# A change to a kernel

A Trainium2 kernel in raw Bass. Each change is traced through the code before it is run; then its result is given, and at the end why.

## The kernel

This version passes the check below. Parts that the changes do not touch are left out, as marked.

~~~python
from contextlib import ExitStack
import concourse.bass as bass
from concourse import mybir
F32 = mybir.dt.float32
I32 = mybir.dt.int32
ALU = mybir.AluOpType
ACT = mybir.ActivationFunctionType
AX = mybir.AxisListType.X
P = 128
LANES = 4
GROW, GROW_STEPS = (3.4445, -4.7750, 2.0315), 11
POLISH, POLISH_STEPS = (1.875, -1.25, 0.375), 3
POLAR_STEPS = GROW_STEPS + POLISH_STEPS
def adaln_block(nc, x, W_up, W_v, W_proj, identity, W_scan_raw, gate_w, w1, w2, c, wmod, out):
    B, T, C = x.shape
    E, _, F = w1.shape
    J = T // P
    HD = C // LANES
    KEYS = LANES - 1
    FC = F // P
    SCALE = float(HD) ** -0.5
    LEVELS = T.bit_length() - 1
    SPLIT = 2
    STEPS_BESIDE, STEPS_AFTER = 3, 2
    assert C == P and J == 8
    SLOTS = 2 * J
    PAIRS = B // 2
    BLOCKS = 2 * SLOTS + E - 1
    MOST = 2 * P * J // P
    CHUNK = 8
    CHUNKS = -(-BLOCKS // CHUNK)
    ZERO_ROWS = 13
    assert BLOCKS % ZERO_ROWS == 0
    order = [(b, n) for pair in range(0, B, 2) for n in range(LEVELS) for b in (pair, pair + 1)]
    SA, CA, GA, SB, CB, GB = range(6)
    with ExitStack() as ctx:
        def sb(name, shape, dt=F32):
            return ctx.enter_context(nc.sbuf_tensor(name, shape, dt))
        def ps(name, shape):
            return ctx.enter_context(nc.psum_tensor(name, shape, F32))
        def sem(name):
            return ctx.enter_context(nc.semaphore(name))
# ... lines 43 to 59 left out
        before = sb("before", [P, E, E])
# ... lines 61 to 69 left out
        q_sb = sb("q_sb", [P, B, J, C])
        v_sb = sb("v_sb", [P, B, J, C])
        left = sb("left", [P, 2, J, C])
# ... lines 73 to 80 left out
        score = sb("score", [P, 2, J, LANES, KEYS])
        low = sb("low", [P, 2, J, LANES])
        shifted = sb("shifted", [P, 2, J, LANES, LANES])
# ... lines 84 to 88 left out
        z_sq = both
        ms = sb("ms", [P, 2, J, LANES])
        arg = sb("arg", [P, 2, J, LANES])
        ln_arg = sb("ln_arg", [P, 2, J, LANES])
        guess = sb("guess", [P, 2, J, LANES])
        newton = sb("newton", [P, 2, J, LANES])
        root = sb("root", [P, 2, J, LANES])
# ... lines 96 to 127 left out
        row = sb("row", [P, PAIRS, 2, SLOTS], I32)
# ... lines 129 to 135 left out
        sorted_h = [nc.dram_tensor(f"sorted_h{i}", (BLOCKS * P, C), F32).ap() for i in range(PAIRS)]
        sorted_y = [nc.dram_tensor(f"sorted_y{i}", (BLOCKS * P, C), F32).ap() for i in range(PAIRS)]
# ... lines 138 to 157 left out
        hid_t_full, hid_t_ready, y_full, y_ready = (
            sem("hid_t_full"), sem("hid_t_ready"), sem("y_full"), sem("y_ready"))
        zeros_ready, zeroed = sem("zeros_ready"), sem("zeroed")
        rows_in, rows_out = [sem("rows_in0"), sem("rows_in1")], [sem("rows_out0"), sem("rows_out1")]
        scattered = [sem(f"scattered{i}") for i in range(PAIRS)]
        gathered = [sem(f"gathered{b}") for b in range(B)]
        centred_ready, sq_ready, var_ready, var_ln, var_exp, h_ready = (
            sem("centred_ready"), sem("sq_ready"), sem("var_ready"), sem("var_ln"), sem("var_exp"), sem("h_ready"))
        left_in = [sem("left_in0"), sem("left_in1")]
        keys_ready, both_ready, pool_prod, own_prod = (
            sem("keys_ready"), sem("both_ready"), sem("pool_prod"), sem("own_prod"))
        summed, terms_ready, pool_sum = sem("summed"), sem("terms_ready"), sem("pool_sum")
        shifted_ready, expo_ready, z_ready, zsq_ready = (
            sem("shifted_ready"), sem("expo_ready"), sem("z_ready"), sem("zsq_ready"))
        arg_ready, guess_ready, scaled_ready, state_ready = (
            sem("arg_ready"), sem("guess_ready"), sem("scaled_ready"), sem("state_ready"))
        qv_ready, lead_ready, route_exp, chosen_ready, place_ready = (
            sem("qv_ready"), sem("lead_ready"), sem("route_exp"), sem("chosen_ready"), sem("place_ready"))
        final_ready, stored = sem("final_ready"), sem("stored")
        dve_done, act_done, pool_done = sem("dve_done"), sem("act_done"), sem("pool_done")
        T_EARLY, V_EARLY = 3, 2
        t_use, v_use = {}, {}
        for b in range(B):
            t_use["h", b], t_use["v", b] = 2 * len(t_use) + T_EARLY, 2 * len(t_use) + T_EARLY + 2
            v_use["q", b] = len(v_use) + V_EARLY
        beside = {}
        def put(position, *item):
            beside.setdefault(position, []).append(item)
        for pair in range(PAIRS):
            b0, b1 = 2 * pair, 2 * pair + 1
# ... lines 188 to 200 left out
            put(at + 4, "gate", b0)
            put(at + 4, "inverse_root", b1)
            put(at + 4, "modulate", b1)
            put(at + 4, "rank", b0)
            put(at + 5, "route_exp", b0)
            put(at + 5, "gate", b1)
            put(at + 5, "weigh", b0)
            put(at + 5, "rank", b1)
            put(at + 6, "route_exp", b1)
            put(at + 6, "weigh", b1)
            put(at + 7, "count", pair)
            put(at + 7, "place", pair)
            for k in range(4):
                put(at + 7 + k, "scatter", pair, k)
            put(at + 12, "load", pair * CHUNKS)
            put(at + 12, "load", pair * CHUNKS + 1)
        steps = [(pair, i) for pair in range(PAIRS) for i in range(BLOCKS + 3)]
        last_stage = len(order) - 1
        position = 2 * LEVELS + 12
        for i in range(BLOCKS + 3):
            put(position, "step", 0, i)
            if i % (STEPS_BESIDE if position <= last_stage else STEPS_AFTER) == (
                    STEPS_BESIDE if position <= last_stage else STEPS_AFTER) - 1:
                position += 1
        last = 2 * LEVELS * PAIRS + 12
        for i in range(BLOCKS + 3):
            put(last, "step", 1, i)
        for pair in range(PAIRS):
            for b in (2 * pair, 2 * pair + 1):
                put(last + 1 + b, "gather", b)
                put(last + 1 + b, "final", b)
        positions = max(beside) + 1
        h_users = [(("h", b), ("q", b)) for b in range(B)]
        for n in range(positions):
            if n < len(order):
                t_use[order[n]], v_use[order[n]] = 2 * len(t_use) + T_EARLY, len(v_use) + V_EARLY
            for kind, *of in beside.get(n, ()):
                if kind == "proj":
                    t_use["qv", of[0]], v_use["proj", of[0]] = 2 * len(t_use) + T_EARLY, len(v_use) + V_EARLY
                    h_users.append((("qv", of[0]), ("proj", of[0])))
                if kind == "gate":
                    t_use["h2", of[0]], v_use["gate", of[0]] = 2 * len(t_use) + T_EARLY, len(v_use) + V_EARLY
                    h_users.append((("h2", of[0]), ("gate", of[0])))
                if kind == "count":
                    v_use["count", of[0]] = len(v_use) + V_EARLY
        def run_beside(n, does):
            for kind, *of in beside.get(n, ()):
                if kind in does:
                    does[kind](*of)
        def centre_step(b):
            return 3 * b if b else 0
        def variance_step(b):
            return 3 * b + 1 if b else 1
        def scale_step(b):
            return 3 * b + 2 if b else 2
        def transpose_step(b):
            return 3 * b + 4
        def left_dmas(level):
            return 3 if (1 << level) < J else 2
        def left_count(b, level):
            earlier = [n for (bb, n) in order[:order.index((b, level)) + 1] if bb % 2 == b % 2]
            return 16 * sum(left_dmas(n) for n in earlier)
        block = ctx.enter_context(nc.Block())
        @block.sync
        def _(sp):
            sp.dma_start(scan_raw[:], W_scan_raw).then_inc(polar_in, 16)
            sp.dma_start(wmod_sb, wmod).then_inc(mod_in, 16)
            for b in range(B):
                sp.dma_start(x_sb[:, b], x[b].rearrange("(p j) c -> p j c", j=J)).then_inc(x_in, 16)
            sp.dma_start(w1_sb[:], w1.rearrange("e c f -> c e f")).then_inc(experts_in, 16)
            sp.dma_start(w2_sb[:], w2.rearrange("e (k p) c -> p e k c", p=P)).then_inc(experts_in, 16)
            sp.wait_ge(zeros_ready, 1)
            for pair in range(PAIRS):
                for a in range(BLOCKS // ZERO_ROWS):
                    sp.dma_start(sorted_h[pair].rearrange("(p a) c -> p (a c)", p=P)
                                 [:, a * ZERO_ROWS * C:(a + 1) * ZERO_ROWS * C], zeros).then_inc(zeroed, 16)
            sp.wait_ge(ident_ready, 1)
            for n, (b, level) in enumerate(order):
                d = 1 << level
                if level == 0:
                    sp.wait_ge(v_free, v_use["q", b] + 1)
                    if b >= 2:
                        sp.wait_ge(state_ready, order.index((b - 2, LEVELS - 1)) + 1)
                else:
                    sp.wait_ge(state_ready, order.index((b, level - 1)) + 1)
                dst, src = left[:, b % 2], q_sb[:, b]
                if d < J:
                    sp.dma_start(dst[:, d:J], src[:, 0:J - d]).then_inc(left_in[b % 2], 16)
                    sp.dma_start(dst[1:P, 0:d], src[0:P - 1, J - d:J]).then_inc(left_in[b % 2], 16)
                    sp.dma_start(dst[0:1, 0:d], ident[0:1, 0:d]).then_inc(left_in[b % 2], 16)
                else:
                    a = d // J
                    sp.dma_start(dst[a:P], src[0:P - a]).then_inc(left_in[b % 2], 16)
                    sp.dma_start(dst[0:a], ident[0:a]).then_inc(left_in[b % 2], 16)
            for b in range(B):
                sp.wait_ge(final_ready, b + 1)
                sp.dma_start(out[b].rearrange("(p j) c -> p j c", j=J), x_sb[:, b]).then_inc(stored, 16)
            sp.wait_ge(stored, 16 * B)
        @block.gpsimd
        def _(pool):
            nc.gpsimd.memset(eye[:], 0.0).then_inc(pool_done, 1)
            nc.gpsimd.memset(before[:], 0.0).then_inc(pool_done, 1)
            pool.wait_ge(pool_done, 2)
            nc.gpsimd.affine_select(out=eye[:], in_=eye[:], compare_op=ALU.not_equal, fill=1.0, base=0,
                                    pattern=[[-1, P]], channel_multiplier=1).then_inc(consts, 1)
            nc.gpsimd.affine_select(out=before[:], in_=before[:], compare_op=ALU.is_ge, fill=1.0, base=0,
                                    pattern=[[-1, E], [1, E]], channel_multiplier=0).then_inc(consts, 1)
            nc.gpsimd.memset(zeros, 0.0).then_inc(zeros_ready, 1)
            nc.gpsimd.memset(upper[:], 0.0).then_inc(pool_done, 1)
            pool.wait_ge(pool_done, 3)
            nc.gpsimd.affine_select(out=upper[:], in_=upper[:], compare_op=ALU.is_ge, fill=1.0, base=0,
                                    pattern=[[-1, P]], channel_multiplier=1).then_inc(consts, 1)
            nc.gpsimd.iota(many_i[:], [[P, MOST]], base=0, channel_multiplier=0).then_inc(consts, 1)
            nc.gpsimd.iota(block_no_i[:], [[1, BLOCKS]], base=0, channel_multiplier=0).then_inc(consts, 1)
            pool.wait_ge(ident_in, 16)
            nc.gpsimd.tensor_copy(ident[:], ident_row[:].rearrange("p (j c) -> p j c", j=1)
                                  .to_broadcast([P // 2, J, C])).then_inc(ident_ready, 1)
            tt = nc.gpsimd.tensor_tensor
            def differences(n):
                b, level = order[n]
                if level == 0:
                    pool.wait_ge(v_free, v_use["q", b] + 1)
                else:
                    pool.wait_ge(state_ready, order.index((b, level - 1)) + 1)
                if n >= 1:
                    pool.wait_ge(own_prod, n)
                    pool.wait_ge(pool_prod, n)
                q4 = q_sb[:, b].rearrange("p j (l d) -> p j l d", l=LANES)
                tt(keys[:], q4[:, :, 1:LANES, :], q4[:, :, 0:1, :].to_broadcast([P, J, KEYS, HD]),
                   ALU.subtract).then_inc(keys_ready, 1)
            def products(n):
                b, level = order[n]
                s = b % 2
                pool.wait_ge(left_in[s], left_count(b, level))
                for half in range(2):
                    at = slice(half * J // 2, (half + 1) * J // 2)
                    tt(both[:, s, at], q_sb[:, b, at], left[:, s, at], ALU.add).then_inc(both_ready, 1)
                pool.wait_ge(keys_ready, n + 1)
                if n >= 1:
                    pool.wait_ge(summed, 2 * n)
                l4 = left[:, s].rearrange("p j (l d) -> p j l d", l=LANES)
                for l in range(SPLIT, LANES):
                    last = tt(prod[:, :, l], l4[:, :, l:l + 1, :].to_broadcast([P, J, KEYS, HD]), keys[:], ALU.mult)
                last.then_inc(pool_prod, 1)
            def add_terms(n):
                s = order[n][0] % 2
                pool.wait_ge(terms_ready, n + 1)
                tt(z[:, s].rearrange("p j (l d) -> p j l d", l=LANES), terms[:, :, :, 0], terms[:, :, :, 1],
                   ALU.add).then_inc(pool_sum, 1)
            def finish(n):
                b, level = order[n]
                s = b % 2
                pool.wait_ge(scaled_ready, n + 1)
                tt(q_sb[:, b], left[:, s], z[:, s], ALU.add).then_inc(state_ready, 1)
            def scatter(pair, part):
                if part == 0:
                    pool.wait_ge(place_ready, pair + 1)
                    pool.wait_ge(zeroed, 16 * PAIRS * (BLOCKS // ZERO_ROWS))
                for k in range(2):
                    for i in range(part * SLOTS // 4, (part + 1) * SLOTS // 4):
                        nc.gpsimd.indirect_dma_start(
                            out=sorted_h[pair], out_offset=bass.IndirectOffsetOnAxis(ap=row[:, pair, k, i:i + 1], axis=0),
                            in_=q_sb[:, 2 * pair + i // J, i % J, :], in_offset=None,
                            bounds_check=BLOCKS * P - 1).then_inc(scattered[pair], 16)
            def gather(b):
                pair = b // 2
                for a in range(2):
                    pool.wait_ge(rows_out[a], 16 * ((CHUNKS * (pair + 1) + 1 - a) // 2))
                for k, dst in ((0, v_sb), (1, q_sb)):
                    for j in range(J):
                        i = (b % 2) * J + j
                        nc.gpsimd.indirect_dma_start(
                            out=dst[:, b, j, :], out_offset=None, in_=sorted_y[pair],
                            in_offset=bass.IndirectOffsetOnAxis(ap=row[:, pair, k, i:i + 1], axis=0),
                            bounds_check=BLOCKS * P - 1).then_inc(gathered[b], 16)
            differences(0)
            products(0)
            differences(1)
            for n in range(positions):
                if n < len(order):
                    add_terms(n)
                    if n + 1 < len(order):
                        products(n + 1)
                    finish(n)
                    if n + 2 < len(order):
                        differences(n + 2)
                run_beside(n, {"scatter": scatter, "gather": gather})
        @block.scalar
        def _(act):
            act.dma_start(ct[:], c.rearrange("b c -> c b"), allow_slow_non_contiguous=True).then_inc(mod_in, 16)
            act.dma_start(w_raw[:, 0], W_up).then_inc(weights_in, 16)
            act.dma_start(w_raw[:, 1], W_v).then_inc(weights_in, 16)
            act.dma_start(w_raw[:, 2], W_proj).then_inc(weights_in, 16)
            act.dma_start(gate[:], gate_w).then_inc(weights_in, 16)
            act.dma_start(ident_row[:], identity.rearrange("(a c) -> a c", a=1)
                          .to_broadcast([P // 2, C])).then_inc(ident_in, 16)
            nc.scalar.preload_act_table_set("natural_log_exp_and_others")
            act.wait_ge(mod_in, 32)
            nc.scalar.activation(ct_e[:], ct[:], ACT.Exp, scale=-1.0).then_inc(silu_exp, 1)
            def modulation_out(b):
                area, full, free = ((ps_t, t_full, t_free), (ps_v, v_full, v_free))[b % 2]
                act.wait_ge(full, b // 2 + 1)
                nc.scalar.activation(mod[:, b].rearrange("p (a m) c -> p a (m c)", a=2),
                                     area[:].rearrange("p (a n) -> p a n", a=2)[:, :, 0:3 * C],
                                     ACT.Copy).then_inc(free, 1)
            def weights_out():
                act.wait_ge(t_full, 3)
                nc.scalar.activation(w_t[:], ps_t[:, 0:3 * P].rearrange("p (n c) -> p n c", n=3),
                                     ACT.Copy).then_inc(t_free, 1)
            def evacuate(dst, key, halves=(0, 1)):
                for half in halves:
                    at = slice(half * 512, (half + 1) * 512)
                    act.wait_ge(t_full, t_use[key] + half + 1)
                    nc.scalar.activation(dst[:, at], ps_t[:, at], ACT.Copy).then_inc(t_free, 1)
            def q_out(b):
                act.wait_ge(v_full, v_use["q", b] + 1)
                nc.scalar.activation(q_sb[:, b].rearrange("p j c -> p (j c)"), ps_v[:], ACT.Copy).then_inc(v_free, 1)
            def v_out(b):
                evacuate(v_sb[:, b].rearrange("p j c -> p (j c)"), ("v", b))
            def squares(k):
                act.wait_ge(centred_ready, k + 1)
                b = k % B
                nc.scalar.activation(q_sb[:, b], v_sb[:, b], ACT.Square, scale=float(C) ** -0.5).then_inc(sq_ready, 1)
            def inverse_root(k):
                act.wait_ge(var_ready, k + 1)
                b = k % B
                nc.scalar.activation(stat[:, b, 2], stat[:, b, 1], ACT.Ln).then_inc(var_ln, 1)
                act.wait_ge(var_ln, k + 1)
                nc.scalar.activation(stat[:, b, 3], stat[:, b, 2], ACT.Exp, scale=-0.5).then_inc(var_exp, 1)
# ... lines 430 to 460 left out
            def root_guess(n):
                s = order[n][0] % 2
                act.wait_ge(arg_ready, n + 1)
                nc.scalar.activation(ln_arg[:, s], arg[:, s], ACT.Ln).then_inc(act_done, 1)
                act.wait_ge(act_done, n + 2)
                nc.scalar.activation(guess[:, s], ln_arg[:, s], ACT.Exp, scale=-0.5).then_inc(guess_ready, 1)
            def square_out(n):
                s = order[n][0] % 2
                act.wait_ge(z_ready, n + 1)
                nc.scalar.activation(z_sq[:, s], z[:, s], ACT.Square, scale=float(HD) ** -0.5).then_inc(zsq_ready, 1)
            def transposed_out(use):
                at = [key for key, _ in h_users].index(use)
                act.wait_ge(v_full, v_use[h_users[at - 1][1]] + 1)
                evacuate(h_t, use)
            def proj(b):
                transposed_out(("qv", b))
                act.wait_ge(v_full, v_use["proj", b] + 1)
                nc.scalar.activation(v_sb[:, b].rearrange("p j c -> p (j c)"), ps_v[:], ACT.Copy).then_inc(v_free, 1)
            def gate_out(b):
                transposed_out(("h2", b))
                act.wait_ge(v_full, v_use["gate", b] + 1)
                nc.scalar.activation(logit[:, b % 2].rearrange("p j e -> p (j e)"), ps_v[:, 0:J * E],
                                     ACT.Copy).then_inc(v_free, 1)
            def exponentials(b):
                act.wait_ge(lead_ready, b + 1)
                nc.scalar.activation(route_e[:, b % 2], logit[:, b % 2], ACT.Exp).then_inc(route_exp, 1)
            def count(pair):
                act.wait_ge(v_full, v_use["count", pair] + 1)
                nc.scalar.activation(counts[:].rearrange("p a n -> p (a n)"), ps_v[:, 0:2 * E * SLOTS],
                                     ACT.Copy).then_inc(v_free, 1)
            def chunk(dram, q):
                first = (q % CHUNKS) * CHUNK
                n = min(CHUNK, BLOCKS - first)
                return (dram[q // CHUNKS][first * P:(first + n) * P].rearrange("(k p) c -> p k c", p=P),
                        rows_sb[:, q % 2, 0:n])
            def load(q):
                if q >= 2:
                    act.wait_ge(rows_out[q % 2], 16 * (q // 2))
                if q % CHUNKS < 2:
                    act.wait_ge(scattered[q // CHUNKS], 16 * 2 * SLOTS)
                src, dst = chunk(sorted_h, q)
                act.dma_start(dst, src).then_inc(rows_in[q % 2], 16)
            def store(q):
                dst, src = chunk(sorted_y, q)
                act.dma_start(dst, src).then_inc(rows_out[q % 2], 16)
            def expert_step(pair, i):
                g = pair * BLOCKS + i
# ... lines 508 to 534 left out
            for n in range(positions):
# ... lines 536 to 538 left out
                if n < len(order):
# ... lines 540 to 545 left out
                    if n >= 1:
                        root_guess(n - 1)
                    act.wait_ge(shifted_ready, n + 1)
                    nc.scalar.activation(expo[:, s], shifted[:, s], ACT.Exp, scale=SCALE).then_inc(expo_ready, 1)
                run_beside(n, {"proj": proj, "squares": lambda b: squares(B + b), "gate": gate_out,
                               "inverse_root": lambda b: inverse_root(B + b), "route_exp": exponentials,
# ... lines 552 to 555 left out
        def _(pe):
            def transposes(src, key, ready=None):
                pe.wait_ge(t_free, t_use[key])
                for half in range(2):
                    if ready is not None:
                        pe.wait_ge(*ready[half])
                    for j in range(half * J // 2, (half + 1) * J // 2):
                        last = nc.tensor.transpose(ps_t[:, j * P:(j + 1) * P], src[:, j], eye[:])
                    last.then_inc(t_full, 1)
            def products(src_t, rhs, key, width, t_key):
                pe.wait_ge(v_free, v_use[key])
                for j in range(J):
                    if j % (J // 2) == 0:
                        pe.wait_ge(t_free, t_use[t_key] + j // (J // 2) + 1)
                    last = nc.tensor.matmul(ps_v[:, j * width:(j + 1) * width], src_t[:, j * P:(j + 1) * P], rhs,
                                            start=True, stop=True)
                last.then_inc(v_full, 1)
            def modulation(b):
                area, full, free = ((ps_t, t_full, t_free), (ps_v, v_full, v_free))[b % 2]
                if b == 0:
                    pe.wait_ge(silu_ready, 1)
                if b >= 2:
                    pe.wait_ge(free, 1)
                for a in range(2):
                    last = nc.tensor.matmul(area[:, a * 512:a * 512 + 3 * C], ct_silu[:, b:b + 1].to_broadcast([P, P]),
                                            wmod_sb[:, a * 3 * C:(a + 1) * 3 * C], start=True, stop=True)
                last.then_inc(full, 1)
            def weights():
                pe.wait_ge(weights_in, 64)
                pe.wait_ge(t_free, 2)
                for n in range(3):
                    last = nc.tensor.transpose(ps_t[:, n * P:(n + 1) * P], w_raw[:, n], eye[:])
                last.then_inc(t_full, 1)
            def qv_piece(b, i):
                if i == 0:
                    pe.wait_ge(v_free, v_use["q", b])
                    pe.wait_ge(t_free, t_use["h", b] + 2)
                if i < 8:
                    area, full = (ps_v, v_full) if i < 4 else (ps_t, t_full)
                    for j in (2 * (i % 4), 2 * (i % 4) + 1):
                        last = nc.tensor.matmul(area[:, j * P:(j + 1) * P], h_t[:, j * P:(j + 1) * P], w_t[:, i // 4],
                                                start=True, stop=True)
                    if i == 3 or i >= 4 and i % 2:
                        last.then_inc(full, 1)
            def beside(k, gap):
                if gap == 2 and k < 2:
# ... lines 602 to 612 left out
            pe.wait_ge(polar_in, 16)
            nc.tensor.matmul(ps_h[:, 0, 0:P], scan_raw[:], scan_raw[:], start=True, stop=True).then_inc(gram_done, 1)
            pe.wait_ge(norm_sum, 1)
            pe.wait_ge(dve_const, 3)
            nc.tensor.matmul(ps_h[:, 1, 0:1], ones[:], norm_in[:], start=True, stop=True).then_inc(norm_total, 1)
            pe.wait_ge(consts, 2)
            nc.tensor.transpose(ps_h[:, 0, P:2 * P], scan_raw[:], eye[:]).then_inc(gram_done, 1)
            for k in range(POLAR_STEPS):
                pe.wait_ge(next_copied, k + 1)
                pe.wait_ge(next_t_copied, k + 1)
                nc.tensor.matmul(ps_h[:, 0, 0:P], polar[:, 0], polar[:, 0], start=True, stop=True).then_inc(gram_done, 1)
                beside(k, 0)
                pe.wait_ge(gram_copied, k + 1)
                nc.tensor.matmul(ps_h[:, 1, 0:P], gram[:], gram[:], start=True, stop=True).then_inc(square_done, 1)
                beside(k, 1)
                pe.wait_ge(poly_ready, k + 1)
                nc.tensor.matmul(ps_y[:, 0, 0:P], polar[:, 1], poly[:], start=True, stop=True)
                nc.tensor.matmul(ps_y[:, 1, 0:P], poly[:], polar[:, 1], start=True, stop=True).then_inc(next_done, 1)
                beside(k, 2)
            for gap in range(9):
                beside(POLAR_STEPS + gap // 3, gap % 3)
            pe.wait_ge(w_scan_ready, 1)
            def proj(b):
                pe.wait_ge(qv_ready, b + 1)
                transposes(q_sb[:, b], ("qv", b))
                products(h_t, w_t[:, 2], ("proj", b), C, ("qv", b))
            def gate_products(b):
                pe.wait_ge(h_ready, B + b + 1)
                transposes(q_sb[:, b], ("h2", b))
                products(h_t, gate[:], ("gate", b), E, ("h2", b))
            def count(pair):
                pe.wait_ge(chosen_ready, 2 * pair + 2)
                pe.wait_ge(v_free, v_use["count", pair])
                each = chosen[:].rearrange("p e i -> p (e i)")
                nc.tensor.matmul(ps_v[:, 0:E * SLOTS], upper[:], each, start=True, stop=True)
                nc.tensor.matmul(ps_v[:, E * SLOTS:2 * E * SLOTS], ones[:], each, start=True,
                                 stop=True).then_inc(v_full, 1)
            def expert(pair, i):
                return nc.tensor.value_load(expert_of[0:1, pair, i:i + 1], min_val=0, max_val=E - 1)
            def expert_step(pair, i):
# ... lines 653 to 664 left out
                if 0 <= i - 1 < BLOCKS:
# ... lines 666 to 669 left out
                    nc.tensor.matmul(ps_h[:, 0], rows_t[:, (g - 1) % 2], w1_sb[:, bass.ds(e, 1), :]
                                     .rearrange("p a f -> p (a f)"), start=True, stop=True).then_inc(hid_full, 1)
                if 0 <= i - 2 < BLOCKS:
                    pe.wait_ge(hid_ready, g - 1)
                    if g >= 3:
                        pe.wait_ge(hid_t_ready, g - 2)
                    for f in range(FC):
                        last = nc.tensor.transpose(ps_h[:, 1, f * P:(f + 1) * P], hid[:, g % 2, f * P:(f + 1) * P],
                                                   eye[:])
                    last.then_inc(hid_t_full, 1)
                if 0 <= i - 3 < BLOCKS:
                    e = expert(pair, i - 3)
# ... lines 682 to 684 left out
                    for f in range(FC):
                        last = nc.tensor.matmul(ps_y[:, 1, 0:C], hid_t[:, (g - 3) % 2, f],
                                                w2_sb[:, bass.ds(e, 1), f, :].rearrange("p a c -> p (a c)"),
                                                start=(f == 0), stop=(f == FC - 1))
                    last.then_inc(y_full, 1)
            for n in range(positions):
                if n < len(order):
# ... lines 692 to 696 left out
        def _(dve):
            count = [0]
            def step(ins):
                ins.then_inc(dve_done, 1)
                count[0] += 1
                return count[0]
            def after(n):
                dve.wait_ge(dve_done, n)
            tt, ts, stt = nc.vector.tensor_tensor, nc.vector.tensor_scalar, nc.vector.scalar_tensor_tensor
            nc.vector.memset(ones[:], 1.0).then_inc(dve_const, 1)
            for l in range(LANES):
                last = nc.vector.memset(lane_sq[:, :, l:l + 1], float((l + 1) ** 2))
            last.then_inc(dve_const, 1)
            dve.wait_ge(consts, 1)
            after(step(ts(eye_grow[:], eye[:], GROW[0], None, ALU.mult)))
            ts(eye_polish[:], eye[:], POLISH[0], None, ALU.mult).then_inc(dve_const, 1)
            nc.vector.memset(none[:], 0.0)
            nc.vector.memset(expert_end[:], 0.0)
# ... lines 715 to 724 left out
            dve.wait_ge(norm_total, 1)
            ts(norm_in[:], ps_h[:, 1, 0:1], 1e-18, None, ALU.max).then_inc(norm_total, 1)
            def rows(b, m):
                return mod[:, b, m:m + 1, :].to_broadcast([P, J, C])
            def per_token(a):
                return a.rearrange("p (j c) -> p j c", c=1).to_broadcast([P, J, C])
            def centre(k, b):
                n = step(nc.vector.tensor_reduce(stat[:, b, 0], x_sb[:, b], AX, ALU.add))
                after(n)
                stt(out=v_sb[:, b], in0=per_token(stat[:, b, 0]), scalar=-1.0 / C, in1=x_sb[:, b], op0=ALU.mult,
                    op1=ALU.add).then_inc(centred_ready, 1)
            def variance(k, b):
                dve.wait_ge(sq_ready, k + 1)
                n = step(nc.vector.tensor_reduce(stat[:, b, 4], q_sb[:, b], AX, ALU.add))
                after(n)
                ts(stat[:, b, 1], stat[:, b, 4], 1e-5, None, ALU.add).then_inc(var_ready, 1)
            def modulate(k, b, scale_row, shift_row):
                dve.wait_ge(var_exp, k + 1)
# ... lines 743 to 752 left out
                after(n)
                tt(q_sb[:, b], v_sb[:, b], rows(b, shift_row), ALU.add).then_inc(h_ready, 1)
            def scale_rows():
                for m in (CA, CB):
                    n = step(ts(mod[:, :, m], mod[:, :, m], 1.0, None, ALU.add))
                after(n)
            def gate_rows():
                for m in (GA, GB):
                    n = step(ts(sign, mod[:, :, m], 0.0, 2.0, ALU.is_ge, ALU.mult))
                    n = step(stt(out=size, in0=mod[:, :, m], scalar=-1.0, in1=mod[:, :, m], op0=ALU.mult, op1=ALU.max))
                    after(n)
                    n = step(ts(size, size, 0.25, None, ALU.max))
                    after(n)
                    n = step(stt(out=mod[:, :, m], in0=sign, scalar=-1.0, in1=size, op0=ALU.add, op1=ALU.mult))
                    after(n)
# ... lines 768 to 797 left out
            gate_rows()
            dve.wait_ge(zeroed, 16 * PAIRS * (BLOCKS // ZERO_ROWS))
            def scores(n):
                b, level = order[n]
                s = b % 2
                dve.wait_ge(keys_ready, n + 1)
                dve.wait_ge(left_in[s], left_count(b, level))
                l4 = left[:, s].rearrange("p j (l d) -> p j l d", l=LANES)
                for l in range(SPLIT):
                    last = tt(prod[:, :, l], l4[:, :, l:l + 1, :].to_broadcast([P, J, KEYS, HD]), keys[:], ALU.mult)
                last.then_inc(own_prod, 1)
            def join(n):
                s = order[n][0] % 2
                dve.wait_ge(pool_sum, n + 1)
                dve.wait_ge(v_free, v_use[order[n]] + 1)
                z4 = z[:, s].rearrange("p j (l d) -> p j l d", l=LANES)
                tt(z4, z4, terms[:, :, :, 2], ALU.add).then_inc(z_ready, 1)
            def sum_products(n, own):
                s = order[n][0] % 2
                dve.wait_ge(own_prod if own else pool_prod, n + 1)
                lanes = slice(0, SPLIT) if own else slice(SPLIT, LANES)
                nc.vector.tensor_reduce(score[:, s, :, lanes], prod[:, :, lanes], AX, ALU.add).then_inc(summed, 1)
            def soften(n):
                s = order[n][0] % 2
                dve.wait_ge(summed, 2 * n + 2)
                k = step(nc.vector.tensor_reduce(low[:, s], score[:, s], AX, ALU.max, negate=True))
                after(k)
                k = step(ts(shifted[:, s, :, :, 0], low[:, s], 0.0, None, ALU.min))
                after(k)
                tt(shifted[:, s, :, :, 1:], score[:, s], shifted[:, s, :, :, 0:1].to_broadcast([P, J, LANES, KEYS]),
                   ALU.add).then_inc(shifted_ready, 1)
            def mean_square(n):
                o = order[n][0] % 2
                dve.wait_ge(zsq_ready, n + 1)
                k = step(nc.vector.tensor_reduce(ms[:, o], z_sq[:, o].rearrange("p j (l d) -> p j l d", l=LANES),
                                                 AX, ALU.add))
                after(k)
                stt(out=arg[:, o], in0=ms[:, o], scalar=1e-8, in1=lane_sq[:], op0=ALU.add,
                    op1=ALU.mult).then_inc(arg_ready, 1)
            def normalise(n):
                s = order[n][0] % 2
                dve.wait_ge(guess_ready, n + 1)
                k = step(tt(newton[:, s], guess[:, s], guess[:, s], ALU.mult))
                after(k)
                k = step(stt(out=newton[:, s], in0=newton[:, s], scalar=-0.5, in1=arg[:, s], op0=ALU.mult, op1=ALU.mult))
                after(k)
                k = step(stt(out=root[:, s], in0=newton[:, s], scalar=1.5, in1=guess[:, s], op0=ALU.add, op1=ALU.mult))
                after(k)
                z4 = z[:, s].rearrange("p j (l d) -> p j l d", l=LANES)
                tt(z4, z4, root[:, s].rearrange("p j (l d) -> p j l d", d=1).to_broadcast([P, J, LANES, HD]),
                   ALU.mult).then_inc(scaled_ready, 1)
            def mix(n):
                b, level = order[n]
                s = b % 2
                dve.wait_ge(expo_ready, n + 1)
                k = step(nc.vector.tensor_reduce(total[:, s], expo[:, s], AX, ALU.add))
                after(k)
                k = step(nc.vector.reciprocal(recip[:, s], total[:, s]))
                after(k)
                k = step(tt(att[:, s], expo[:, s, :, :, 1:], recip[:, s].rearrange("p j (l m) -> p j l m", m=1)
                            .to_broadcast([P, J, LANES, KEYS]), ALU.mult))
                after(k)
                dve.wait_ge(v_full, v_use[b, level] + 1)
                v4 = ps_v[:].rearrange("p (j m d) -> p j m d", m=LANES, d=HD)
                for m in range(KEYS):
                    last = tt(terms[:, :, :, m], att[:, s, :, :, m:m + 1].to_broadcast([P, J, LANES, HD]),
                              v4[:, :, 1 + m:2 + m].to_broadcast([P, J, LANES, HD]), ALU.mult)
                    if m == 1:
                        last.then_inc(terms_ready, 1)
                after(step(last))
                tt(terms[:, :, :, 2], terms[:, :, :, 2], v4[:, :, 0:1].to_broadcast([P, J, LANES, HD]),
                   ALU.add).then_inc(v_free, 1)
            def qv(b):
                dve.wait_ge(state_ready, order.index((b, LEVELS - 1)) + 1)
                tt(q_sb[:, b], q_sb[:, b], v_sb[:, b], ALU.mult).then_inc(qv_ready, 1)
            def residual(b):
                dve.wait_ge(v_free, v_use["proj", b] + 1)
                k = step(tt(v_sb[:, b], v_sb[:, b], rows(b, GA), ALU.mult))
                after(k)
                k = step(tt(x_sb[:, b], x_sb[:, b], v_sb[:, b], ALU.add))
                after(k)
                centre(B + b, b)
# ... lines 880 to 917 left out
            def place_rows(pair):
# ... lines 919 to 957 left out
                after(k)
                nc.vector.tensor_copy(row[:, pair], row_f[:]).then_inc(place_ready, 1)
            def final(b):
                dve.wait_ge(gathered[b], 16 * 2 * J)
                step(tt(v_sb[:, b], v_sb[:, b], per_token(weight[:, b, 0]), ALU.mult))
                k = step(tt(q_sb[:, b], q_sb[:, b], per_token(weight[:, b, 1]), ALU.mult))
                after(k)
                k = step(tt(v_sb[:, b], v_sb[:, b], q_sb[:, b], ALU.add))
                after(k)
                k = step(tt(v_sb[:, b], v_sb[:, b], rows(b, GB), ALU.mult))
                after(k)
                tt(x_sb[:, b], v_sb[:, b], x_sb[:, b], ALU.add).then_inc(final_ready, 1)
            for n in range(positions):
                if n < len(order):
                    scores(n)
                if 1 <= n <= len(order):
                    mean_square(n - 1)
                if n < len(order):
                    sum_products(n, own=True)
                if 1 <= n <= len(order):
                    normalise(n - 1)
                if n < len(order):
                    sum_products(n, own=False)
                    soften(n)
                    mix(n)
                    join(n)
                run_beside(n, {"qv": qv, "residual": residual, "variance": lambda b: variance(B + b, b),
                               "modulate": lambda b: modulate(B + b, b, CB, SB), "rank": rank_experts,
                               "weigh": weigh, "place": place_rows, "final": final})
_INS = ['L0_attn_x', 'L0_attn_W_up', 'L0_attn_W_v', 'L0_attn_W_proj', 'L0_attn_identity', 'L0_attn_W_scan_raw',
        'L0_ffn_gate_w', 'L0_ffn_w1', 'L0_ffn_w2', 'L0_c', 'L0_wmod']
_OUTS = [((4, 1024, 128), 'float32')]
def kernel(**inputs):
    import numpy as _np
    import concourse.bacc as _bacc
    from concourse import mybir as _mybir
# ... lines 994 to 996 left out
    for name in _INS:
        a = _np.ascontiguousarray(inputs[name])
        arrays[f"in_{name}_dram"] = a
        args.append(nc.dram_tensor(f"in_{name}_dram", a.shape, _mybir.dt.from_np(a.dtype), kind="ExternalInput").ap())
    for i, (shape, dtype) in enumerate(_OUTS):
        dt = _mybir.dt.from_np(_np.dtype(dtype))
        args.append(nc.dram_tensor(f"out_{i}_dram", shape, dt, kind="ExternalOutput").ap())
# ... lines 1004 to 1008 left out
~~~

## The check

Each version is built for the chip and then run in the instruction-level simulator with its race detector on. The run must end, and the outputs must be finite and agree with the reference within bounds. A version can fail by a data race, a semaphore race, a deadlock, NaN or inf, wrong values, a read of memory that it has not written, or a refusal by the build. The simulator fills memory that was never written with NaN and refuses most reads of bytes that still belong to an earlier tile.

## Change 1, to the kernel above

~~~diff
--- before.py
+++ after.py
@@ -22,6 +22,7 @@
     LEVELS = T.bit_length() - 1
     SPLIT = 2
     STEPS_BESIDE, STEPS_AFTER = 3, 2
+    SCATTERS = 4
     assert C == P and J == 8
     SLOTS = 2 * J
     PAIRS = B // 2
@@ -169,8 +170,8 @@
         summed, terms_ready, pool_sum = sem("summed"), sem("terms_ready"), sem("pool_sum")
         shifted_ready, expo_ready, z_ready, zsq_ready = (
             sem("shifted_ready"), sem("expo_ready"), sem("z_ready"), sem("zsq_ready"))
-        arg_ready, guess_ready, scaled_ready, state_ready = (
-            sem("arg_ready"), sem("guess_ready"), sem("scaled_ready"), sem("state_ready"))
+        arg_ready, guess_ready, scaled_ready, half_ready, state_ready = (
+            sem("arg_ready"), sem("guess_ready"), sem("scaled_ready"), sem("half_ready"), sem("state_ready"))
         qv_ready, lead_ready, route_exp, chosen_ready, place_ready = (
             sem("qv_ready"), sem("lead_ready"), sem("route_exp"), sem("chosen_ready"), sem("place_ready"))
         final_ready, stored = sem("final_ready"), sem("stored")
@@ -210,19 +211,27 @@
             put(at + 6, "weigh", b1)
             put(at + 7, "count", pair)
             put(at + 7, "place", pair)
-            for k in range(4):
-                put(at + 7 + k, "scatter", pair, k)
-            put(at + 12, "load", pair * CHUNKS)
-            put(at + 12, "load", pair * CHUNKS + 1)
-        steps = [(pair, i) for pair in range(PAIRS) for i in range(BLOCKS + 3)]
+            if pair < PAIRS - 1:
+                first = range(0, 2 * SLOTS, SCATTERS)
+                for k, i in enumerate(first):
+                    put(at + 8 + k, "scatter_early", pair, i, min(i + 2, 2 * SLOTS))
+                    put(at + 8 + k, "scatter", pair, i + 2, min(i + SCATTERS, 2 * SLOTS))
+                load_at = at + 8 + len(first) + 1
+            else:
+                put(at + 7, "scatter", pair, 0, 2 * SLOTS)
+                load_at = at + 8
+            put(load_at, "load", pair * CHUNKS)
+            put(load_at, "load", pair * CHUNKS + 1)
+            if pair == 0:
+                position = load_at
         last_stage = len(order) - 1
-        position = 2 * LEVELS + 12
+        here = 0
         for i in range(BLOCKS + 3):
             put(position, "step", 0, i)
-            if i % (STEPS_BESIDE if position <= last_stage else STEPS_AFTER) == (
-                    STEPS_BESIDE if position <= last_stage else STEPS_AFTER) - 1:
-                position += 1
-        last = 2 * LEVELS * PAIRS + 12
+            here += 1
+            if here == (STEPS_BESIDE if position <= last_stage else STEPS_AFTER) and position < load_at - 1:
+                position, here = position + 1, 0
+        last = load_at
         for i in range(BLOCKS + 3):
             put(last, "step", 1, i)
         for pair in range(PAIRS):
@@ -255,11 +264,9 @@
             return 3 * b + 2 if b else 2
         def transpose_step(b):
             return 3 * b + 4
-        def left_dmas(level):
-            return 3 if (1 << level) < J else 2
+        LEFT_DMAS = 3
         def left_count(b, level):
-            earlier = [n for (bb, n) in order[:order.index((b, level)) + 1] if bb % 2 == b % 2]
-            return 16 * sum(left_dmas(n) for n in earlier)
+            return 16 * LEFT_DMAS * sum(bb % 2 == b % 2 for bb, _ in order[:order.index((b, level)) + 1])
         block = ctx.enter_context(nc.Block())
         @block.sync
         def _(sp):
@@ -277,20 +284,23 @@
             sp.wait_ge(ident_ready, 1)
             for n, (b, level) in enumerate(order):
                 d = 1 << level
+                dst, src, mid = left[:, b % 2], q_sb[:, b], J // 2
                 if level == 0:
                     sp.wait_ge(v_free, v_use["q", b] + 1)
                     if b >= 2:
                         sp.wait_ge(state_ready, order.index((b - 2, LEVELS - 1)) + 1)
-                else:
-                    sp.wait_ge(state_ready, order.index((b, level - 1)) + 1)
-                dst, src = left[:, b % 2], q_sb[:, b]
                 if d < J:
+                    if level > 0:
+                        sp.wait_ge(state_ready, order.index((b, level - 1)) + 1)
                     sp.dma_start(dst[:, d:J], src[:, 0:J - d]).then_inc(left_in[b % 2], 16)
                     sp.dma_start(dst[1:P, 0:d], src[0:P - 1, J - d:J]).then_inc(left_in[b % 2], 16)
                     sp.dma_start(dst[0:1, 0:d], ident[0:1, 0:d]).then_inc(left_in[b % 2], 16)
                 else:
                     a = d // J
-                    sp.dma_start(dst[a:P], src[0:P - a]).then_inc(left_in[b % 2], 16)
+                    sp.wait_ge(half_ready, order.index((b, level - 1)) + 1)
+                    sp.dma_start(dst[a:P, 0:mid], src[0:P - a, 0:mid]).then_inc(left_in[b % 2], 16)
+                    sp.wait_ge(state_ready, order.index((b, level - 1)) + 1)
+                    sp.dma_start(dst[a:P, mid:J], src[0:P - a, mid:J]).then_inc(left_in[b % 2], 16)
                     sp.dma_start(dst[0:a], ident[0:a]).then_inc(left_in[b % 2], 16)
             for b in range(B):
                 sp.wait_ge(final_ready, b + 1)
@@ -351,17 +361,19 @@
                 b, level = order[n]
                 s = b % 2
                 pool.wait_ge(scaled_ready, n + 1)
-                tt(q_sb[:, b], left[:, s], z[:, s], ALU.add).then_inc(state_ready, 1)
-            def scatter(pair, part):
-                if part == 0:
+                for half, ready in ((0, half_ready), (1, state_ready)):
+                    at = slice(half * J // 2, (half + 1) * J // 2)
+                    tt(q_sb[:, b, at], left[:, s, at], z[:, s, at], ALU.add).then_inc(ready, 1)
+            def scatter(pair, start, end):
+                if start == 0:
                     pool.wait_ge(place_ready, pair + 1)
                     pool.wait_ge(zeroed, 16 * PAIRS * (BLOCKS // ZERO_ROWS))
-                for k in range(2):
-                    for i in range(part * SLOTS // 4, (part + 1) * SLOTS // 4):
-                        nc.gpsimd.indirect_dma_start(
-                            out=sorted_h[pair], out_offset=bass.IndirectOffsetOnAxis(ap=row[:, pair, k, i:i + 1], axis=0),
-                            in_=q_sb[:, 2 * pair + i // J, i % J, :], in_offset=None,
-                            bounds_check=BLOCKS * P - 1).then_inc(scattered[pair], 16)
+                for n in range(start, end):
+                    k, i = divmod(n, SLOTS)
+                    nc.gpsimd.indirect_dma_start(
+                        out=sorted_h[pair], out_offset=bass.IndirectOffsetOnAxis(ap=row[:, pair, k, i:i + 1], axis=0),
+                        in_=q_sb[:, 2 * pair + i // J, i % J, :], in_offset=None,
+                        bounds_check=BLOCKS * P - 1).then_inc(scattered[pair], 16)
             def gather(b):
                 pair = b // 2
                 for a in range(2):
@@ -381,6 +393,7 @@
                     add_terms(n)
                     if n + 1 < len(order):
                         products(n + 1)
+                    run_beside(n, {"scatter_early": scatter})
                     finish(n)
                     if n + 2 < len(order):
                         differences(n + 2)
@@ -817,35 +830,44 @@
                 dve.wait_ge(own_prod if own else pool_prod, n + 1)
                 lanes = slice(0, SPLIT) if own else slice(SPLIT, LANES)
                 nc.vector.tensor_reduce(score[:, s, :, lanes], prod[:, :, lanes], AX, ALU.add).then_inc(summed, 1)
-            def soften(n):
-                s = order[n][0] % 2
-                dve.wait_ge(summed, 2 * n + 2)
-                k = step(nc.vector.tensor_reduce(low[:, s], score[:, s], AX, ALU.max, negate=True))
-                after(k)
-                k = step(ts(shifted[:, s, :, :, 0], low[:, s], 0.0, None, ALU.min))
-                after(k)
-                tt(shifted[:, s, :, :, 1:], score[:, s], shifted[:, s, :, :, 0:1].to_broadcast([P, J, LANES, KEYS]),
-                   ALU.add).then_inc(shifted_ready, 1)
             def mean_square(n):
                 o = order[n][0] % 2
                 dve.wait_ge(zsq_ready, n + 1)
-                k = step(nc.vector.tensor_reduce(ms[:, o], z_sq[:, o].rearrange("p j (l d) -> p j l d", l=LANES),
-                                                 AX, ALU.add))
+                return step(nc.vector.tensor_reduce(ms[:, o], z_sq[:, o].rearrange("p j (l d) -> p j l d", l=LANES),
+                                                    AX, ALU.add))
+            def root_argument(n, k):
+                o = order[n][0] % 2
                 after(k)
                 stt(out=arg[:, o], in0=ms[:, o], scalar=1e-8, in1=lane_sq[:], op0=ALU.add,
                     op1=ALU.mult).then_inc(arg_ready, 1)
-            def normalise(n):
-                s = order[n][0] % 2
-                dve.wait_ge(guess_ready, n + 1)
-                k = step(tt(newton[:, s], guess[:, s], guess[:, s], ALU.mult))
-                after(k)
-                k = step(stt(out=newton[:, s], in0=newton[:, s], scalar=-0.5, in1=arg[:, s], op0=ALU.mult, op1=ALU.mult))
-                after(k)
-                k = step(stt(out=root[:, s], in0=newton[:, s], scalar=1.5, in1=guess[:, s], op0=ALU.add, op1=ALU.mult))
-                after(k)
-                z4 = z[:, s].rearrange("p j (l d) -> p j l d", l=LANES)
-                tt(z4, z4, root[:, s].rearrange("p j (l d) -> p j l d", d=1).to_broadcast([P, J, LANES, HD]),
-                   ALU.mult).then_inc(scaled_ready, 1)
+            def softmax_norm(n, m):
+                if n is not None:
+                    s = order[n][0] % 2
+                    dve.wait_ge(summed, 2 * n + 2)
+                    k = step(nc.vector.tensor_reduce(low[:, s], score[:, s], AX, ALU.max, negate=True))
+                if m is not None:
+                    o = order[m][0] % 2
+                    dve.wait_ge(guess_ready, m + 1)
+                    i = step(tt(newton[:, o], guess[:, o], guess[:, o], ALU.mult))
+                if n is not None:
+                    after(k)
+                    k = step(ts(shifted[:, s, :, :, 0], low[:, s], 0.0, None, ALU.min))
+                if m is not None:
+                    after(i)
+                    i = step(stt(out=newton[:, o], in0=newton[:, o], scalar=-0.5, in1=arg[:, o], op0=ALU.mult,
+                                 op1=ALU.mult))
+                if n is not None:
+                    after(k)
+                    tt(shifted[:, s, :, :, 1:], score[:, s], shifted[:, s, :, :, 0:1]
+                       .to_broadcast([P, J, LANES, KEYS]), ALU.add).then_inc(shifted_ready, 1)
+                if m is not None:
+                    after(i)
+                    i = step(stt(out=root[:, o], in0=newton[:, o], scalar=1.5, in1=guess[:, o], op0=ALU.add,
+                                 op1=ALU.mult))
+                    after(i)
+                    z4 = z[:, o].rearrange("p j (l d) -> p j l d", l=LANES)
+                    tt(z4, z4, root[:, o].rearrange("p j (l d) -> p j l d", d=1).to_broadcast([P, J, LANES, HD]),
+                       ALU.mult).then_inc(scaled_ready, 1)
             def mix(n):
                 b, level = order[n]
                 s = b % 2
@@ -971,14 +993,16 @@
                 if n < len(order):
                     scores(n)
                 if 1 <= n <= len(order):
-                    mean_square(n - 1)
+                    k = mean_square(n - 1)
                 if n < len(order):
                     sum_products(n, own=True)
                 if 1 <= n <= len(order):
-                    normalise(n - 1)
+                    root_argument(n - 1, k)
                 if n < len(order):
                     sum_products(n, own=False)
-                    soften(n)
+                if n <= len(order):
+                    softmax_norm(n if n < len(order) else None, n - 1 if n >= 1 else None)
+                if n < len(order):
                     mix(n)
                     join(n)
                 run_beside(n, {"qv": qv, "residual": residual, "variance": lambda b: variance(B + b, b),
~~~

### Trace

1. The diff, hunk by hunk.
 - `SCATTERS = 4` is a new constant.
 - `half_ready` is a new semaphore.
 - The schedule changes: scatter pieces, load positions, the placing of pair 0's steps, and `last`. The list `steps` goes away.
 - `left_count` becomes three DMAs at every level.
 - SP's copies of `left` for `d >= J` split at `mid = 4`, the first half on `half_ready`.
 - Pool's `finish` becomes two halves, and `scatter` takes a range of 0..32.
 - Pool runs `scatter_early` between `products(n + 1)` and `finish(n)`.
 - On DVE, `soften`, `mean_square` and `normalise` are recut as `mean_square`, `root_argument` and `softmax_norm`, and the main loop is reordered to match.

2. Schedule numbers. T = 1024 gives LEVELS = 10, and B = 4 gives `len(order)` = 40. The old first step position `2 * LEVELS + 12` came one after the load at `at + 12`, which goes with `at` = 19 and 39 (its own line is left out). BLOCKS = 31 + E, and E = 8 gives 39, divisible by 13. For pair 0, `first` is 0,4,...,28, so there are eight positions, 27..34. At 27, early takes 0..1 and late 2..3; at 30, early takes 12..13 and late 14..15; at 34, early takes 28..29 and late 30..31. All 32 are issued once. `load_at` is 36, then 47 for pair 1.

3. Do pair 0's 42 steps end before pair 1's? Three each at 36..39 make 12; two each at 40..45 make 12; the guard `position < load_at - 1` stops at 46, which takes the other 18. Pair 1's loads sit at 47, put before its steps. Load 5 waits for `rows_out[1]` of 32 (chunks 1, 3) and load 6 for `rows_out[0]` of 48 (chunks 0, 2, 4), all belonging to pair 0. The order holds.

4. Does crowding 18 steps into position 46 block `place` there? The puts of the pair loop precede the steps, so ACT and PE do `count` of pair 1 first, and DVE's `place` needs only that. The bodies of `expert_step` are partly left out; pair 0's steps formerly spanned 32..48 beside the same stages, and the t/v use tables number no steps.

5. Can `scatter_early` deadlock? At Pool position 27 it waits `place_ready` 1 before `finish(27)`. DVE's `place` is at 26, after `join(26)`, which needs `add_terms(26)`, already issued by Pool. `count` at 26 needs PE and ACT at 26, whose printed waits need nothing from `finish(27)`. DVE's position 26 needs `products(26)`, issued at Pool position 25. No cycle. Only `start == 0` waits; later pieces follow in Pool's order. ACT's load at 36 waits 512 on `scattered[0]`, which is 32 × 16, issued by Pool position 34.

6. Pair 1's scatter is one run at 46, also after `place_ready` 2 can come. Its 32 DMAs read `q_sb` of batches 2 and 3, next overwritten by gathers that wait for `rows_out`, beyond the loads that wait for `scattered[1]`. Pair 0's scattered rows are in `q_sb` of batches 0 and 1, which the running scan, now on 2 and 3, does not write. The destination rows are chosen by `row`, only the issue order differs.

7. Is `left_count` still exact? For `d < J` (levels 0..2) there are three copies, and for levels 3..9 two halves plus `dst[0:a]`, again three. Level 0 gives 48, level 3 gives 192, level 9 gives 480; the next batch on that slot continues to 528. Could an early half copy fill an earlier wait? Pool passed its wait in `products` before `finish`, and DVE passed `scores` before `scaled_ready`, on which `half_ready` depends. Both waits are behind it.

8. Does the first half copy overwrite `left[:, s, 0:4]` under a reader? Its readers are `both`, the Pool and DVE products, and half 0 of `finish`. The products ended before DVE could raise `scaled_ready`, since `sum_products` waits for `own_prod` and `pool_prod`. Half 0 of `finish` raises `half_ready` itself. Half 1 reads 4..7, and the copy into those, like `dst[0:a]` over all eight, waits for `state_ready`. The source half is written by the instruction that signals. Closed, with `state_ready` counting `order.index + 1` once per `finish`, as does `half_ready`.

9. Consumers that wait only for `state_ready` now rely on half 0 being done too: levels 1 and 2 on SP and its level 0 of batches 2 and 3, `qv`, `differences`. The Trainium skill's GPSIMD page says an instruction completes when all eight cores are done, while each core goes on by itself; as each core works through its instructions in turn, half 1 done everywhere implies half 0 done. Its warning about another core's partitions does not bite, because these tensor operations stay within their own partitions. `products` also relies on one increment for its two lanes.

10. `softmax_norm` on DVE. With n = 0 and m None: `low`, `after(k)`, lane 0 of `shifted`, `after(k)`, the add. With n = 20 and m = 19: slots s = 0 and o = 1 (batches 2 and 1); `low`, `newton`, then `after(k)` for `low`, `after(i)` for `newton`, and again for each later read; `root` is waited on before `z4`. With n = 40: only m = 39. Could a wait for k be met by i's increment? The skill's PSUM page calls VectorE's queue strict FIFO, and `step` numbers rise in program order, so k's count comes from k. `root_argument` carries `ms`'s number across `sum_products`, so that read-after-write has its semaphore. The `arg` read in `newton` is covered by `guess_ready`, since ACT read `arg` after `arg_ready`.

11. Can the reorder deadlock? `shifted_ready` n+1 comes after `guess_ready` n, as before. ACT issues `root_guess(n - 1)` before waiting for `shifted_ready`, and `arg_ready` comes from `root_argument` earlier on DVE. `scaled_ready` for n now follows `pool_prod` of n+1, and Pool issues `products(n + 1)` before `finish(n)`. At n = 19, `products(20)` needs SP's level 0 of batch 2, hence `state_ready` 19, from `finish(18)`: earlier. At n = 39 no product is wanted.

12. The riskiest new access is the half copy into `left[:, s, 0:4]` beside the second half of `finish`; the disjoint slices and `half_ready` close it. The removed `steps` has no printed user. The forecast is a pass, the remaining doubt lying in the unprinted expert code.

Verdict before the run: it passes the check (chance of passing: 88 in 100).

### Result

The version passed the check.

## Why change 1 passed

A near version failed with a data race:

~~~text
RaceCondition: Single-core race (core 0)
WRITE(left) without proper synchronization with prior op READ(left) which is Pool instruction #28, but this WRITE is only synchronized with Pool instructions through #27. The current op is SDMA packets on HWDGE queue of SP (qSPDynamicHW) engines 0,1,2,3,4,5,6,7,8,9,10,11,12,13,14,15 (#22 on engine 0).
Prior Instruction I-327 :  PL TensorTensor out=[dt.float32@q_sb_set+512:[[4096, 128], [1, 512]]] in=[dt.float32@left_set+512:[[2048, 128], [1, 512]], dt.float32@z_set+512:[[2048, 128], [1, 512]]] op=AluOpType.add  update:S[state_ready]++1
[cut]
~~~

From that version to this one (the hunks that bear on the fault; 2 others are left out):

~~~diff
--- before.py
+++ after.py
@@ -286,24 +285,20 @@
             for n, (b, level) in enumerate(order):
                 d = 1 << level
+                dst, src, mid = left[:, b % 2], q_sb[:, b], J // 2
                 if level == 0:
                     sp.wait_ge(v_free, v_use["q", b] + 1)
                     if b >= 2:
                         sp.wait_ge(state_ready, order.index((b - 2, LEVELS - 1)) + 1)
-                else:
-                    sp.wait_ge(half_ready, order.index((b, level - 1)) + 1)
-                dst, src, mid = left[:, b % 2], q_sb[:, b], J // 2
                 if d < J:
-                    sp.dma_start(dst[:, d:d + mid], src[:, 0:mid]).then_inc(left_in[b % 2], 16)
+                    if level > 0:
+                        sp.wait_ge(state_ready, order.index((b, level - 1)) + 1)
+                    sp.dma_start(dst[:, d:J], src[:, 0:J - d]).then_inc(left_in[b % 2], 16)
+                    sp.dma_start(dst[1:P, 0:d], src[0:P - 1, J - d:J]).then_inc(left_in[b % 2], 16)
+                    sp.dma_start(dst[0:1, 0:d], ident[0:1, 0:d]).then_inc(left_in[b % 2], 16)
                 else:
                     a = d // J
+                    sp.wait_ge(half_ready, order.index((b, level - 1)) + 1)
                     sp.dma_start(dst[a:P, 0:mid], src[0:P - a, 0:mid]).then_inc(left_in[b % 2], 16)
-                if level > 0:
                     sp.wait_ge(state_ready, order.index((b, level - 1)) + 1)
-                if d < J:
-                    sp.dma_start(dst[1:P, 0:d], src[0:P - 1, J - d:J]).then_inc(left_in[b % 2], 16)
-                    if d < mid:
-                        sp.dma_start(dst[:, d + mid:J], src[:, mid:J - d]).then_inc(left_in[b % 2], 16)
-                    sp.dma_start(dst[0:1, 0:d], ident[0:1, 0:d]).then_inc(left_in[b % 2], 16)
-                else:
                     sp.dma_start(dst[a:P, mid:J], src[0:P - a, mid:J]).then_inc(left_in[b % 2], 16)
                     sp.dma_start(dst[0:a], ident[0:a]).then_inc(left_in[b % 2], 16)
~~~

The place easiest to break is SP's overwrite of `left` while the second half of `finish` still reads it. That instruction reads columns 4..7 of `left[:, s]` and raises `state_ready`; half 0 raises `half_ready`.

The near version issued `dst[:, d:d + mid]` after only `half_ready`. The shift moves the target: d = 2 writes columns 2..5, of which 4 and 5 are still being read; d = 4 writes exactly 4..7. Its message names that read, `left_set+512` (512 / 128 = column 4) into `q_sb_set+512` (batch 0), synchronized only through Pool #27, one short of #28. It prints no slice for the write; level 1 of batch 0 is likely.

Here every `d < J` copy at level 1 or 2 first passes `sp.wait_ge(state_ready, order.index((b, level - 1)) + 1)`. For `d >= J` the shift runs over partitions, so `dst[a:P, 0:mid]` stays in columns 0..3, which `half_ready` covers, and columns 4..7 wait for `state_ready`. The rule, a write must be ordered after every pending read of its target bytes, comes from the message; the columns come from the code. Behaviour on a chip: not run.

The trace in hindsight. The forecast was right. Step 8 decided it: half 1 reads columns 4..7, the early copy writes 0..3, and the other copies wait for `state_ready`. Step 9 notes that levels 1 and 2 wait only for `state_ready`, but never works out why their column shift needs that. Recounts agree: three copies per level (48, 192, 480, 528), 12 + 12 + 18 = 42 steps, 32 × 16 = 512, and `state_ready` 19 from `finish(18)`. The pass settles, for the simulator, the doubt about the unprinted `expert_step` and the crowded position 46. Steps 2 and 4 rested on things not printed: the line of `at`, the input shape that gives E = 8, and the expert bodies. Step 9's inference that half 1 done implies half 0 done was accepted by the simulator; on a chip, not run.

To carry over. When a producer is split into halves with their own semaphores, work out for each early copy both the source and the shifted destination columns, and check that the destination is not still read by the unsignalled half.
